# A change to a kernel

A Trainium2 kernel in raw Bass. Each change is traced through the code before it is run; then its result is given, and at the end why.

## The inputs

From the reference program:

~~~python
kernel_name = 'mk_gnn_resnorm_d2_gnn_r8_156d92'
~~~

The reference program's inputs, by name, type and shape:

~~~text
x: float32 [6250, 128]
src: int32 [106250]
dst: int32 [106250]
L0_gnn_W_in: float32 [128, 256]
L0_gnn_b_in: float32 [256]
L0_gnn_router_W: float32 [3, 512, 8]
L0_gnn_router_b: float32 [3, 8]
L0_gnn_weak_W: float32 [3, 4, 256, 256]
L0_gnn_weak_b: float32 [3, 4, 256]
L0_gnn_strong_W1: float32 [3, 4, 256, 512]
L0_gnn_strong_b1: float32 [3, 4, 512]
L0_gnn_strong_W2: float32 [3, 4, 512, 256]
L0_gnn_strong_b2: float32 [3, 4, 256]
L0_gnn_conf_W: float32 [3, 256, 1]
L0_gnn_conf_b: float32 [3, 1]
L0_gnn_W_out: float32 [256, 128]
L0_gnn_b_out: float32 [128]
L1_gnn_W1: float32 [128, 128]
L1_gnn_a_src1: float32 [4, 32]
L1_gnn_a_dst1: float32 [4, 32]
L1_gnn_b1: float32 [128]
L1_gnn_W2: float32 [128, 128]
L1_gnn_a_src2: float32 [1, 128]
L1_gnn_a_dst2: float32 [1, 128]
L1_gnn_b2: float32 [128]
~~~

## The kernel

This version passes the check below. Parts that the changes do not touch are left out, as marked.

~~~python
import concourse.bass as bass
from concourse import mybir
from contextlib import ExitStack
F32 = mybir.dt.float32
BF16 = mybir.dt.bfloat16
I32 = mybir.dt.int32
U32 = mybir.dt.uint32
ALU = mybir.AluOpType
ACT = mybir.ActivationFunctionType
AX = mybir.AxisListType
P = 128
N = 6250
E = 106250
GROUPS = -(-N // P)
# ... lines 15 to 18 left out
IN, H, LAYERS = 128, 256, 3
# ... lines 20 to 22 left out
HEADS, HID = 4, 32
HC = HID + 1
GW = HEADS * HC + HEADS
SLOTS = 4
RING = 32
UNITS = RING // SLOTS
GSLOTS = 8
GUNITS = RING // GSLOTS
LEAST = 8
RUN = 64
COLS = GROUPS * RUN + RUN
SMAX = E + GROUPS * LEAST + 2 * RING
# ... lines 35 to 40 stand in the diff
SROWS = 64
SCOLS = ET // SROWS
DCHUNK = 13
EARLY_X = 6
EARLY = (TEAMS - 1) * TEAM
LOWEST = -1.5e38
DUMMY_SCORE = -1.0e38
EPS_LN = 1e-5
EPS_GAT = 1e-16
# ... lines 50 to 52 left out
def gnn_kernel(nc, x, src, dst, W_in, b_in, router_W, router_b, weak_W, weak_b, strong_W1, strong_b1,
# ... lines 54 to 56 left out
    with ctx:
        def sb(name, shape, dt=F32):
            return ctx.enter_context(nc.sbuf_tensor(name, shape, dt))
# ... lines 60 to 68 left out
        h_res = sb("h_res", [P, GROUPS, H])
        x_res = sb("x_res", [P, GROUPS, IN])
# ... lines 71 to 73 left out
        loop_on = sb("loop_on", [P, GROUPS])
        loop_cap = sb("loop_cap", [P, GROUPS])
        ring = sb("ring", [P, RING, H])
# ... lines 77 to 79 left out
        gunit_at = sb("gunit_at", [P, GROUPS + 1], I32)
# ... lines 81 to 84 left out
        ad = [sb(f"ad{i}", [P, GROUPS, HEADS]) for i in range(2)]
        wbuf = sb("wbuf", [P, 10240])
        run_raw = wbuf[:, 0:GROUPS * RUN].bitcast(I32).rearrange("p (g k) -> p g k", k=RUN)
        slots_sb = wbuf[:, GROUPS * RUN:GROUPS * RUN + COLS].bitcast(I32)
        dst_rows = wbuf[:, 0:GROUPS * P].rearrange("p (g e) -> p g e", e=P)
        d_at = GROUPS * RUN + COLS
        bucket1h = wbuf[:, d_at:d_at + GROUPS * P // 2].bitcast(BF16).rearrange("p (g b) -> p g b", b=P)
        wk_w = wbuf[:, 0:2048].rearrange("p (k n) -> p k n", k=2)
        w1_w = wbuf[:, 2048:6144].rearrange("p (k s n) -> p k s n", k=2, s=NS)
        w2_w = wbuf[:, 6144:10240].rearrange("p (c s n) -> p c s n", c=4, s=NS)
# ... lines 95 to 100 stand in the diff
        ones_b = sb("ones_b", [P, P], BF16)
        ones_row = sb("ones_row", [1, P])
        dummy_score = sb("dummy_score", [1, HEADS])
        ring_flat = ring[:].rearrange("p a b -> p (a b)")
        bias_f, bias_s = (ring_flat[:, i * LAYERS * NS * H:(i + 1) * LAYERS * NS * H] for i in range(2))
        strong_parts = ring_flat[:, 2 * LAYERS * NS * H:2 * LAYERS * NS * H + LAYERS * NS * H // 2].bitcast(BF16)
        z_at = d_at + GROUPS * P // 2
        hist = wbuf[0:GROUPS, z_at:z_at + 3 * P].rearrange("p (a n) -> p a n", n=P)
# ... lines 109 to 140 left out
        gat_w = [sb(f"gat_w{i}", [P, P + 2 * HEADS]) for i in range(2)]
        gat_a = [sb(f"gat_a{i}", [P, 2 * HEADS]) for i in range(2)]
        gat_b = [sb(f"gat_b{i}", [P, P]) for i in range(2)]
# ... lines 144 to 146 left out
        h_flat = h_team_t[:].rearrange("p k n -> p (k n)")
        part = sb("part", [P, H])
        agg_flat = agg_team_t[:].rearrange("p k n -> p (k n)")
# ... lines 150 to 163 left out
        w_in = agg_flat[:, 4 * P:4 * P + H]
        b_in_r = agg_flat[0:1, 4 * P + H:4 * P + 2 * H]
        dummy_row = h_flat[0:1, 0:H]
        deg_n, bkt_count, bkt_sum, bkt_base = (part[:, i * GROUPS:(i + 1) * GROUPS] for i in range(4))
        off_all = part[:, 4 * GROUPS:5 * GROUPS + 1]
        off_n = off_all[:, 0:GROUPS]
        room = [t[:].rearrange("p c n -> p (c n)") for t in strong]
        lo1h = room[0][0:SROWS, 0:SCOLS * P // 2].bitcast(BF16).rearrange("p (t n) -> p t n", n=P)
        hi1h = room[0][0:SROWS, SCOLS * P // 2:SCOLS * P // 2 + (SCOLS * GROUPS + 1) // 2].bitcast(BF16)[:, 0:SCOLS * GROUPS].rearrange("p (t n) -> p t n", n=GROUPS)
        sample, lo_i = (room[1][0:SROWS, i * SCOLS:(i + 1) * SCOLS].bitcast(I32) for i in range(2))
        lo_b, hi_b = (room[1][0:SROWS, (2 + i) * SCOLS:(3 + i) * SCOLS].bitcast(BF16)[:, 0:SCOLS] for i in range(2))
        row_f, in_row = (room[1][:, P + i * GROUPS:P + (i + 1) * GROUPS] for i in range(2))
        row_at = room[1][:, P + 2 * GROUPS:P + 3 * GROUPS].bitcast(I32)
# ... lines 177 to 183 stand in the diff
        top_at = sb("top_at", [P, TEAM, 8], U32)
        top_f = sb("top_f", [P, TEAM, 2])
        ex_in = sb("ex_in", [P, TEAM, 2])
        ex = sb("ex", [P, TEAM, 2])
# ... lines 188 to 206 stand in the diff
        ps_weak = [bank("ps_weak_a"), bank("ps_weak_b")]
        ps_gate = bank("ps_gate")
        ps_wide = ctx.enter_context(nc.psum_tensor("ps_wide", [P, 3 * 512], F32))
        ps_moe, ps_tr, ps_sum = (ps_wide[:, i * 512:(i + 1) * 512] for i in range(3))
        terms = ps_wide[:, 0:(GSLOTS + 1) * HEADS * HC].rearrange("p (s h c) -> p s h c", h=HEADS, c=HC)
        ps_mo = [ps_gate, ps_moe]
        ps_team = [ps_tr, ps_sum]
        s_const, s_ints, s_par, s_xin, s_dummy, s_wts = (sem(n) for n in (
# ... lines 215 to 227 left out
        ggathered = [sem(f"ggathered{u}") for u in range(GUNITS)]
        garrived, gring_free = sem("garrived"), sem("gring_free")
        staged = [sem(f"staged{h}") for h in range(2)]
        half_begun, arrived, round_gathered, ring_free, table_done = (sem(n) for n in (
# ... lines 232 to 239 left out
        hout_ready, houtT_ready, houtT_copied, b_out_ready, z_ready, var_ready, rstd_ready = (sem(n) for n in (
            "hout_ready", "houtT_ready", "houtT_copied", "b_out_ready", "z_ready", "var_ready", "rstd_ready"))
        x1_ready, x1T_ready, x1T_copied, row_ready, row_done = (sem(n) for n in (
            "x1_ready", "x1T_ready", "x1T_copied", "row_ready", "row_done"))
        shift_ready, p_ready, neg_ready, nexp_ready, z_done = (sem(n) for n in (
# ... lines 245 to 249 left out
        def span_of(eng, g, table):
            return (eng.value_load(table[0:1, bass.ds(g, 1)], min_val=0, max_val=SMAX),
                    eng.value_load(table[0:1, bass.ds(g + 1, 1)], min_val=1, max_val=SMAX))
# ... lines 253 to 257 left out
        def _(sp):
            with nc.allow_non_contiguous_dma(reason="each 128th of the targets"):
                sp.dma_start(sample, dst.rearrange("(p t e) -> p t e", t=SCOLS, e=P)[:, :, 0]).then_inc(s_ints, 16)
            sp.dma_start(x_res[:], x.rearrange("(g p) n -> p g n", p=P)).then_inc(s_xin, 16)
# ... lines 262 to 273 left out
            with nc.allow_non_contiguous_dma(reason="a few columns of weights"):
# ... lines 275 to 283 left out
                for k, (a_s, a_d) in enumerate(((a_src1, a_dst1), (a_src2, a_dst2))):
                    for h in range(HEADS):
                        rows = slice(HID * h, HID * h + HID) if k == 0 else slice(0, P)
# ... lines 287 to 292 left out
            for t in gat_tab:
                sp.dma_start(t[DUMMY:DUMMY + 1, 0:GW - HEADS], dummy_row[:, 0:GW - HEADS]).then_inc(s_dummy, 16)
                sp.dma_start(t[DUMMY:DUMMY + 1, GW - HEADS:GW], dummy_score[:, :]).then_inc(s_dummy, 16)
            def keep_h0(b):
                n = min(BATCH, GROUPS - b * BATCH)
                sp.wait_ge(s_h0s, b * 2 + (n + 1) // 2)
                sp.dma_start(hidden_tab[0][b * BATCH * P:(b * BATCH + n) * P, :].rearrange("(j p) n -> p j n", p=P),
                             h_res[:, b * BATCH:b * BATCH + n, :]).then_inc(s_h0st, 16)
# ... lines 301 to 307 left out
            for row in PART_ROWS:
                sp.dma_start(wk_parts[row + 1:row + 2, :, :].rearrange("p l n -> p (l n)"), strong_parts[row:row + 1, :]).then_inc(s_strong_parts, 16)
# ... lines 310 to 314 left out
            total = all_slots(sp)
            bodies = total // RING
            for r in range(LAYERS + 2):
# ... lines 318 to 335 left out
                with sp.Fori(1, bodies) as i:
                    for half in range(2):
                        if r < LAYERS:
                            sp.wait_ge(arrived, bodies * (UNITS * r) + i * UNITS + (r + 1 - UNITS + (half + 1) * UNITS // 2))
                        else:
                            k = r - LAYERS
                            sp.wait_ge(garrived, bodies * (GUNITS * k) + i * GUNITS + (k + 1 - GUNITS + (half + 1) * GUNITS // 2))
# ... lines 343 to 346 left out
        def _(pool):
# ... lines 348 to 362 left out
            nc.gpsimd.affine_select(out=ident[:], in_=ident[:], compare_op=ALU.not_equal, fill=1.0,
                                    base=0, pattern=[[-1, P]], channel_multiplier=1)
            nc.gpsimd.affine_select(out=tri[:], in_=tri[:], compare_op=ALU.is_gt, fill=0.0,
                                    base=0, pattern=[[1, P]], channel_multiplier=-1)
            nc.gpsimd.affine_select(out=up_one, in_=up_one, compare_op=ALU.not_equal, fill=1.0,
                                    base=-1, pattern=[[-1, P]], channel_multiplier=1)
# ... lines 369 to 409 left out
            with pool.If(most > RUN):
                pool.wait_ge(s_slotst, 16)
                pool.wait_ge(s_slotst_rest, 16)
                with pool.Fori(0, GROUPS) as g:
                    c0, c1 = span_of(pool, g, cum_full)
# ... lines 415 to 417 left out
                    with pool.Fori(c0, c1) as c:
# ... lines 419 to 435 left out
                        with nc.allow_non_contiguous_dma(reason="one column"):
                            pool.dma_start(slot_tab[:, bass.ds(c, 1)], long_raw[:]).then_inc(s_longst, 16)
# ... lines 438 to 442 left out
            total = all_slots(pool)
            bodies = total // RING
            for r in range(LAYERS + 2):
# ... lines 446 to 462 left out
                def attention_rows(i):
                    for b in range(RING):
                        open_half(b, bodies * LAYERS + i)
                        if b % GSLOTS == SLOTS // 2:
                            pool.wait_ge(gring_free, i * GUNITS + (b // GSLOTS + 2))
                            pool.wait_ge(ggathered[(b // GSLOTS - 1) % GUNITS], i * (16 * GSLOTS) + 16 * GSLOTS)
                            pool.sem_inc(garrived, 1)
                        gather(b).then_inc(ggathered[b // GSLOTS], 16)
# ... lines 471 to 481 left out
                else:
                    pool.wait_ge(ggathered[GUNITS - 1], bodies * (16 * GSLOTS * (r - LAYERS + 1)) + 16 * GSLOTS)
                    pool.sem_inc(garrived, 1)
                pool.sem_inc(round_gathered, 1)
                if r == LAYERS - 1:
                    pool.wait_ge(agg_ready, LAYERS * BATCHES)
                    for g in range(GROUPS):
                        pool.indirect_dma_start(out=x_ring[:, g, :], out_offset=None, in_=x,
                                                in_offset=bass.IndirectOffsetOnAxis(ap=perm[:, g, 0:1], axis=0))\
                            .then_inc(ggathered[GUNITS - 1] if g < GSLOTS else x_landed[(g - GSLOTS) // (3 * TEAM)], 16)
                for g in range(GROUPS):
                    ids = bass.IndirectOffsetOnAxis(ap=perm[:, g, 0:1], axis=0)
                    if r < LAYERS - 1:
                        pool.wait_ge(h_done, r * BATCHES + g // TEAM + 1)
                        pool.indirect_dma_start(out=hidden_tab[r + 1], out_offset=ids, in_=h_res[:, g, :], in_offset=None)\
                            .then_inc(table_done, 16)
                    elif r < LAYERS + 1:
                        pool.wait_ge(row_done, (r - LAYERS + 1) * GROUPS + g + 1)
                        pool.indirect_dma_start(out=gat_tab[r - LAYERS + 1], out_offset=ids, in_=gat_rows[:, g, :], in_offset=None)\
                            .then_inc(table_done, 16)
                    else:
                        pool.wait_ge(z_done, g + 1)
# ... lines 504 to 508 left out
        def _(dve):
# ... lines 510 to 540 left out
            for c, landed in enumerate(row_landed):
                those = slice(c * DCHUNK, min(c * DCHUNK + DCHUNK, GROUPS))
                count = min(DCHUNK, GROUPS - c * DCHUNK)
# ... lines 544 to 560 left out
            nc.vector.tensor_tensor(bucket1h, iota_b[:].unsqueeze(1).to_broadcast([P, GROUPS, P]),
                                    bucket[:].unsqueeze(2).to_broadcast([P, GROUPS, P]), ALU.is_equal).then_inc(s_bkt, 1)
# ... lines 563 to 574 left out
            for g in range(0, GROUPS, BATCH):
                n = min(BATCH, GROUPS - g)
                own = (ps_gate, ps_moe)[g // BATCH % 2][:, 0:n * P].rearrange("p (a b) -> p a b", b=P)
                dve.wait_ge(s_own, g + n)
                dve.drain()
                nc.vector.tensor_tensor(sort_tmp[:, 0:n, :], own, bucket1h[:, g:g + n, :], ALU.mult).then_inc(s_rank, n)
# ... lines 581 to 676 left out
            def compact(g):
                at = dve.value_load(cum_at[0:1, bass.ds(g, 1)], min_val=0, max_val=COLS - RUN)
# ... lines 679 to 685 left out
            total = all_slots(dve)
            all_of = total // SLOTS
            gall_of = total // GSLOTS
            used = dve.value_load(unit_at[0:1, GROUPS:GROUPS + 1], min_val=1, max_val=SMAX)
            gused = dve.value_load(gunit_at[0:1, GROUPS:GROUPS + 1], min_val=1, max_val=SMAX)
            def aggregate(r, q, j):
                g, n = q * TEAM + j, q + r * BATCHES
                c0, c1 = span_of(dve, g, unit_at)
                def rows(u):
                    return ring[:, bass.ds((u % UNITS) * SLOTS, SLOTS), :]
                first, last = all_of * r + c0, all_of * r + c1
# ... lines 697 to 699 left out
                dve.wait_ge(arrived, first + (r + 2))
                nc.vector.tensor_tensor(wide_s, rows(first), from_cur[:].unsqueeze(2).to_broadcast([P, SLOTS, H]), ALU.mult).then_inc(ring_free, 1)
                with dve.Fori(first + 1, last) as u:
                    dve.drain()
                    dve.wait_ge(arrived, u + (r + 2))
                    nc.vector.tensor_tensor(wide_s, wide_s, rows(u), ALU.add).then_inc(ring_free, 1)
# ... lines 706 to 728 left out
            def add_strong(r, q, s, size):
# ... lines 730 to 733 left out
                last = nc.vector.tensor_tensor(hq, hq, scaled[s][:, 0:size, :], ALU.add).then_inc(mo_added, 1)
                if s == NS - 1:
                    dve.drain().then_inc(h_done, 1)
            def add_weak(r, q, j, size):
# ... lines 738 to 742 left out
                nc.vector.tensor_tensor(part[:], experts[:, 0:H], experts[:, H:2 * H], ALU.add).then_inc(weak_added, 1 if size == TEAM else TEAM)
# ... lines 744 to 780 left out
            def residual(b):
                part_of = slice(b * BATCH, min(b * BATCH + BATCH, GROUPS))
                if b < 2:
                    dve.wait_ge(ggathered[GUNITS - 1], 16 * GSLOTS)
# ... lines 785 to 795 left out
            def variances(first, last):
                dve.drain()
                nc.vector.tensor_scalar(ln_r[:, 0, first:last], ln_mv[:, first:last, 1], EPS_LN, None, ALU.add).then_inc(var_ready, 1)
            def normalize(b):
                if b == 0:
                    dve.wait_ge(rstd_ready, 1)
                for g in of_batch(b):
                    nc.vector.tensor_scalar(x_ring[:, g, :], x_ring[:, g, :], ln_mv[:, g, 0:1], ln_r[:, 2, g:g + 1],
                                            ALU.subtract, ALU.mult).then_inc(x1_ready, 1)
            dve.wait_ge(s_hperm, 16 * GROUPS)
            for r in range(LAYERS):
                def step(q, size, after, tail=True, meanwhile=()):
                    def gather_next(j):
                        if j < after:
                            done = aggregate(r, q + 1, j)
                            if j == after - 1:
                                done.then_inc(agg_ready, 1)
# ... lines 813 to 830 left out
                for j in range(TEAM):
                    done = aggregate(r, 0, j)
                done.then_inc(agg_ready, 1)
# ... lines 834 to 838 left out
                if r == LAYERS - 1:
                    variances(0, EARLY)
# ... lines 841 to 845 left out
            variances(EARLY, GROUPS)
            for b in range(2, TEAMS - 1):
                normalize(b)
            dve.wait_ge(rstd_ready, 2)
            normalize(TEAMS - 1)
            normalize(TEAMS)
            dve.drain()
            nc.vector.tensor_copy(x_res[:], x_ring).then_inc(x_kept, 1)
            nc.vector.tensor_tensor(from_cut, iota[:, 0:GSLOTS].unsqueeze(1).to_broadcast([P, GROUPS, GSLOTS]),
                                    gcut[:, 0:GROUPS].unsqueeze(2).to_broadcast([P, GROUPS, GSLOTS]), ALU.is_lt)
            nc.vector.tensor_tensor(to_cut, iota[:, 0:GSLOTS].unsqueeze(1).to_broadcast([P, GROUPS, GSLOTS]),
                                    gcut[:, 1:GROUPS + 1].unsqueeze(2).to_broadcast([P, GROUPS, GSLOTS]), ALU.is_ge)
            dve.drain()
# ... lines 859 to 880 stand in the diff
                    nc.vector.tensor_reduce(m_new[:], score[:].rearrange("p s h -> p h s"), AX.X, ALU.max)
# ... lines 882 to 982 stand in the diff
            nc.scalar.activation(b1_t[:], ps_weak[0][:, 0:LAYERS * NS * 4], ACT.Copy)
            act.drain().then_inc(s_prepP, 1)
            for k in range(2):
                act.wait_ge(s_prepP, 3 + 4 * k)
                nc.scalar.activation(gat_wt[:], ps_weak[0][:, 128:256], ACT.Copy)
                act.drain().then_inc(s_prepP, 1)
                act.wait_ge(s_prepP, 5 + 4 * k)
                nc.scalar.activation(gat_w[k][:, P:P + 2 * HEADS], ps_weak[1][:, 0:2 * HEADS], ACT.Copy)
                act.drain().then_inc(s_prepP, 1)
            def natural_t(b):
                n = min(BATCH, GROUPS - b * BATCH)
                act.wait_ge(s_xT, b + 1)
                nc.scalar.activation(x_nat_t[b % 2][:, 0:n * P], ps_weak[b % 2][:, 0:n * P], ACT.Copy).then_inc(s_xTs, 1)
            def natural_h(b):
                for half in range(2):
                    g = b * BATCH + 2 * half
                    n = min(2, GROUPS - g)
                    if n > 0:
                        act.wait_ge(s_h0, b * 2 + half + 1)
                        nc.scalar.activation(h_res[:, g:g + n, :].rearrange("p j n -> p (j n)"), ps_w1[half][:, 0:n * H], ACT.Copy).then_inc(s_h0s, 1)
# ... lines 1003 to 1008 left out
            with act.Fori(0, GROUPS // 2) as i:
                at = act.value_load(cum_at[0:1, bass.ds(i * 2 + 1, 1)], min_val=0, max_val=COLS - RUN)
                act.wait_ge(s_compact, i * 2 + 2)
                nc.scalar.activation(slots_sb[:, bass.ds(at, RUN)], run_raw[:, bass.ds(i * 2 + 1, 1), :].rearrange("p a k -> p (a k)"),
                                     ACT.Copy).then_inc(s_compact, 1)
            def take_h(r, q, size):
# ... lines 1015 to 1022 left out
                nc.scalar.activation(h_cur4[:, 0:size, :], h_res[:, bass.ds(q * TEAM, size), :], ACT.Copy).then_inc(hcur_ready, 1)
            def take_t(r, q, size, half):
# ... lines 1025 to 1027 left out
                nc.scalar.activation(into[:, half % 2, 0:size * P], ps_team[half % 2][:, 0:size * P], ACT.Copy).then_inc(tr_copied, 1)
# ... lines 1029 to 1037 left out
            def gate_exp(r, q, size):
                act.wait_ge(top_ready, q + (r * BATCHES + 1))
                nc.scalar.activation(ex[:, 0:size, :], ex_in[:, 0:size, :], ACT.Exp).then_inc(exp_ready, 1)
            def relu(r, q, size, s):
                n = q + r * BATCHES
                w(act, w2_ready, n * 2 * NS + 2 * (s - 1))
                for c in range(4):
                    k = (r * NS + s) * 4 + c
                    act.wait_ge(w1_ready, n * 16 + (s * 4 + c + 1))
                    nc.scalar.activation(strong[s % 2][:, c, 0:size * P], ps_w1[c % 2][:, 0:size * P], ACT.Relu, bias=b1_t[:, k:k + 1]).then_inc(relu_ready, 1)
# ... lines 1048 to 1066 left out
            def take_state(r, q, size):
                act.wait_ge(h_done, q + (r * BATCHES + 1))
                nc.scalar.activation(scaled_d[:, 0:size, :], h_res[:, bass.ds(q * TEAM, size), :], ACT.Copy).then_inc(hout_ready, 1)
            def take_state_t(q, size):
                for k in range(2):
                    act.wait_ge(houtT_ready, q * 2 + (k + 1))
                    nc.scalar.activation(state_t[:, k, 0:size * P], ps_team[k][:, 0:size * P], ACT.Copy).then_inc(houtT_copied, 1)
            def take_z(q, size):
                act.wait_ge(b_out_ready, q + 1)
                nc.scalar.activation(h_res[:, bass.ds((q + 1) * TEAM - TEAM, size), 0:IN], ps_tr[:, 0:size * IN].rearrange("p (j n) -> p j n", n=IN),
                                     ACT.Copy).then_inc(z_ready, 1)
# ... lines 1078 to 1119 left out
            def all_rstd(count, first, last):
                act.wait_ge(var_ready, count)
                nc.scalar.activation(ln_r[:, 1, first:last], ln_r[:, 0, first:last], ACT.Ln)
                act.drain()
                nc.scalar.activation(ln_r[:, 2, first:last], ln_r[:, 1, first:last], ACT.Exp, scale=-0.5).then_inc(rstd_ready, 1)
            def batch_operand(b):
                n = min(BATCH, GROUPS - b * BATCH)
                act.wait_ge(x1T_ready, b * BATCH + n)
                nc.scalar.activation(h_team_t[:, b % 2, 0:n * P], ps_team[b % 2][:, 0:n * P], ACT.Copy).then_inc(x1T_copied, n)
            def batch_rows(b):
                for half in range(2):
                    g = b * BATCH + 2 * half
                    n = min(2, GROUPS - g)
                    if n > 0:
                        act.wait_ge(row_ready, g + n)
                        made = (ps_w1, ps_weak)[b % 2][half][:, 0:n * (P + 2 * HEADS)].rearrange("p (j n) -> p j n", n=P + 2 * HEADS)
                        nc.scalar.activation(gat_rows[:, g:g + n, 0:HEADS * HC].rearrange("p j (h c) -> p j h c", c=HC)[:, :, :, 0:HID],
                                             made[:, :, 0:P].rearrange("p j (h c) -> p j h c", c=HID), ACT.Copy)
                        nc.scalar.activation(gat_rows[:, g:g + n, GW - HEADS:GW], made[:, :, P:P + HEADS], ACT.Copy)
                        nc.scalar.activation(ad[0][:, g:g + n, :], made[:, :, P + HEADS:P + 2 * HEADS], ACT.Copy)
                        act.drain().then_inc(row_done, n)
            all_rstd(1, 0, EARLY)
            take_state(LAYERS - 1, TEAMS, 1)
            take_state_t(TEAMS, 1)
            take_z(TEAMS, 1)
            batch_operand(0)
            for b in range(BATCHES):
                if b == 2:
                    all_rstd(2, EARLY, GROUPS)
# ... lines 1149 to 1192 stand in the diff
            pe.wait_ge(s_const, 1)
            pe.wait_ge(s_1h, 1)
            for t in range(SCOLS):
                last = mm(ps_sum[0:GROUPS, 0:P], hi1h[:, t, :], lo1h[:, t, :], start=t == 0, stop=t == SCOLS - 1)
            last.then_inc(s_hist, 1)
            pe.wait_ge(s_tot, 1)
            mm(ps_sum[0:GROUPS, 256:257], tri[0:GROUPS, 0:GROUPS], hist[:, 1, P - 1:P], start=True, stop=True).then_inc(s_pre, 1)
            pe.wait_ge(s_off, 1)
            nc.tensor.transpose(ps_tr[:, P:P + GROUPS], hist[:, 2, :], ident[0:GROUPS, 0:GROUPS]).then_inc(s_offT, 1)
            pe.wait_ge(s_par, 16 * PAR_DMAS)
            nc.tensor.transpose(ps_weak[0][:, 0:LAYERS * NS * 4], b1_rows[:], ident[0:LAYERS * NS * 4, 0:LAYERS * NS * 4]).then_inc(s_prepP, 1)
            for k in range(2):
                pe.wait_ge(s_prepP, 2 + 4 * k)
                nc.tensor.transpose(ps_weak[0][:, 128:256], gat_w[k][:, 0:P], ident[:]).then_inc(s_prepP, 1)
                pe.wait_ge(s_prepP, 4 + 4 * k)
                mm(ps_weak[1][:, 0:2 * HEADS], gat_wt[:], gat_a[k][:], start=True, stop=True).then_inc(s_prepP, 1)
# ... lines 1209 to 1232 left out
            mm(ps_tr[:, 0:GROUPS], wrap, off_all[:, 1:GROUPS + 1], start=False, stop=True).then_inc(s_next, 1)
# ... lines 1234 to 1238 left out
            mm(ps_sum[:, 128:129], tri[:], bkt_sum[:, GROUPS - 1:GROUPS], start=True, stop=True).then_inc(s_below, 1)
            pe.wait_ge(s_base, 1)
            for g in range(GROUPS):
                own = (ps_gate, ps_moe)[g // BATCH % 2][:, g % BATCH * P:(g % BATCH + 1) * P]
                w(pe, s_rank, (g // BATCH - 1) * BATCH)
                mm(own, bkt_base[:, g:g + 1].to_broadcast([P, P]), ident[:], start=True, stop=False)
                mm(own, tri_b[:], bucket1h[:, g, :], start=False, stop=True).then_inc(s_own, 1)
# ... lines 1246 to 1250 left out
            nc.tensor.transpose(ps_tr[0:GROUPS, 256:384], deg_p[:], ident[:]).then_inc(s_degT, 1)
            pe.wait_ge(s_kmax, 1)
            mm(ps_sum[:, 128:128 + GROUPS + 1], kmax[:].to_broadcast([GROUPS, P]), tri[0:GROUPS, 0:GROUPS + 1], start=True, stop=True)
            nc.tensor.transpose(ps_sum[0:1, 256:256 + GROUPS], kmax[:], ident[0:GROUPS, 0:GROUPS]).then_inc(s_cumP, 1)
# ... lines 1255 to 1313 left out
            def turn_state(r, q, done, size):
                pe.wait_ge(hout_ready, done + 1)
# ... lines 1316 to 1320 left out
            def project(done, size):
                pe.wait_ge(houtT_copied, done * 2 + 2)
# ... lines 1323 to 1363 left out
            def batch_operand(b):
                n = min(BATCH, GROUPS - b * BATCH)
                pe.wait_ge(x1_ready, b * BATCH + n)
                if b == 0:
                    pe.wait_ge(z_ready, BATCHES)
                if b > 1:
                    pe.wait_ge(x1T_copied, (b - 1) * BATCH)
                for j in range(n):
                    last = nc.tensor.transpose(ps_team[b % 2][:, j * P:(j + 1) * P], x_ring[:, b * BATCH + j, :], ident[:])
                last.then_inc(x1T_ready, n)
            def batch_rows(b):
                n = min(BATCH, GROUPS - b * BATCH)
                pe.wait_ge(x1T_copied, b * BATCH + n)
                if b > 1:
                    pe.wait_ge(row_done, (b - 1) * BATCH)
                for j in range(n):
                    o = (ps_w1, ps_weak)[b % 2][j // 2][:, j % 2 * (P + 2 * HEADS):(j % 2 + 1) * (P + 2 * HEADS)]
                    mm(o, h_team_t[:, b % 2, j * P:(j + 1) * P], gat_w[0][:], start=True, stop=True).then_inc(row_ready, 1)
            batch_operand(0)
            for b in range(BATCHES):
# ... lines 1384 to 1404 stand in the diff
        'L1_gnn_a_src2', 'L1_gnn_a_dst2', 'L1_gnn_b2']
def kernel(**inputs):
    import numpy as np
    import concourse.bacc as bacc
    from concourse.bass_utils import run_bass_kernel_spmd
    nc = bacc.Bacc("TRN2", target_bir_lowering=False, num_devices=1)
    arrays, args = {}, []
    for name in _INS:
        a = np.ascontiguousarray(inputs[name])
        if name == "x":
            a = np.concatenate([a, np.zeros((NP - N, IN), a.dtype)])
        elif name == "src":
            a = np.concatenate([a, np.zeros(EP - E, a.dtype)])
        elif name == "dst":
# ... lines 1419 to 1421 left out
    args.append(nc.dram_tensor("out", (NP, IN), F32, kind="ExternalOutput").ap())
# ... lines 1423 to 1425 left out
~~~

## The check

Each version is built for the chip and then run in the instruction-level simulator with its race detector on. The run must end, and the outputs must be finite and agree with the reference within bounds. A version can fail by a data race, a semaphore race, a deadlock, NaN or inf, wrong values, a read of memory that it has not written, or a refusal by the build. The simulator fills memory that was never written with NaN and refuses most reads of bytes that still belong to an earlier tile. The race detector takes semaphore waits and drains, with what follows from them, as order. Queue order serves between TensorE's matmuls and transposes, except in the row-tile case below; on another engine it does not order a compute instruction's write after an earlier compute instruction's read, whatever the distance. It also counts as data races, when nothing orders them, two engines on one PSUM bank and 32-partition quadrant, reads included; two matmuls from different row tiles of one tiling mode into one bank and quadrant; and two Pool instructions in which different Q7 cores both read or both write the same 16 partitions, the cores being counted from each operand's start partition. A wait on an engine's compute instruction covers its earlier compute instructions. Most reads of SBUF or PSUM bytes last written under another tensor's name are refused, padding included.

## Change 1, to the kernel above

~~~diff
--- before.py
+++ after.py
@@ -35,6 +35,10 @@
 CAP = SMAX + RUN
 STRIDE = 12
 BATCH = 4
+GBATCH = 7
+GBATCHES = GROUPS // GBATCH
+CHUNKS = H // (GSLOTS * HEADS)
+PLAIN, LAST, FIRST = 5, 6, 7
 TEAM = 4
 TEAMS = GROUPS // TEAM
 BATCHES = TEAMS + 1
@@ -95,6 +99,8 @@
         from_cut = wbuf[:, GROUPS * GW:GROUPS * GW + GROUPS * GSLOTS].rearrange("p (g s) -> p g s", s=GSLOTS)
         to_cut = wbuf[:, GROUPS * (GW + GSLOTS):GROUPS * (GW + 2 * GSLOTS)].rearrange("p (g s) -> p g s", s=GSLOTS)
         gat_rows = h_res[:, :, 0:GW]
+        own_score = h_res[:, :, GW:GW + HEADS]
+        targets = h_res[:].rearrange("p g (c n) -> p (g c) n", n=GSLOTS * HEADS)
         iota = sb("iota", [P, P])
         iota_b = sb("iota_b", [P, P], BF16)
         ident = sb("ident", [P, P])
@@ -177,7 +183,9 @@
         x_nat_t = [scaled_d[:].rearrange("p j n -> p (j n)")[:, i * BATCH * P:(i + 1) * BATCH * P] for i in range(2)]
         sort_tmp = room[1][:, ET:ET + 4 * P].rearrange("p (a n) -> p a n", n=P)
         node, last_at = (room[1][:, ET + 4 * P + i * GROUPS:ET + 4 * P + (i + 1) * GROUPS] for i in range(2))
-        y, y_neg, y_exp = (room[1][:, i * P:(i + 1) * P] for i in range(3))
+        y = agg_flat[:, 0:GBATCH * P]
+        y_t = h_flat[:, 0:GBATCH * P]
+        y_neg, y_exp = (room[1][:, i * GBATCH * P:(i + 1) * GBATCH * P] for i in range(2))
         logit_t = sb("logit_t", [NE + 1, TEAM * P])
         logit = sb("logit", [P, TEAM, NE + 1])
         top = sb("top", [P, TEAM, 8])
@@ -188,19 +196,16 @@
         gate_n = sb("gate_n", [P, TEAM, 4])
         gate_ab = sb("gate_ab", [P, 2, TEAM, NE])
         gates = sb("gates", [P, TEAM, NE])
-        x1 = [agg_flat[:, i * IN:(i + 1) * IN] for i in range(2)]
-        x1_t = [agg_flat[:, (2 + i) * IN:(3 + i) * IN] for i in range(2)]
         ln_st = sb("ln_st", [P, TEAM, 6])
-        ln_of = sb("ln_of", [P, 2, 2])
+        gln_st = room[0][:, 0:GBATCH * 6].rearrange("p (j n) -> p j n", n=6)
+        gln_mv = room[0][:, 64:64 + GBATCH * 2].rearrange("p (j n) -> p j n", n=2)
+        gln_r = room[0][:, 128:128 + GBATCH * 3].rearrange("p (a j) -> p a j", j=GBATCH)
+        rden = room[0][:, 192:192 + GBATCH * HEADS].rearrange("p (j h) -> p j h", h=HEADS)
         ln_mv = sb("ln_mv", [P, GROUPS, 2])
         ln_r = sb("ln_r", [P, 3, GROUPS])
-        ad_inner = sb("ad_inner", [P, 2, GSLOTS, HEADS])
-        ad_cut = sb("ad_cut", [P, GSLOTS, HEADS])
         score = sb("score", [P, GSLOTS + 1, HEADS])
         m_new = sb("m_new", [P, HEADS])
         shifted = sb("shifted", [P, GSLOTS + 1, HEADS])
-        gacc = sb("gacc", [P, HEADS, HC])
-        rden = sb("rden", [P, HEADS])
         def bank(name):
             return ctx.enter_context(nc.psum_tensor(name, [P, 512], F32))
         ps_w1 = [bank("ps_w1a"), bank("ps_w1b")]
@@ -859,22 +864,35 @@
             nc.vector.tensor_scalar(from_cut, from_cut, 2.0 * DUMMY_SCORE, None, ALU.mult)
             nc.vector.tensor_scalar(to_cut, to_cut, 2.0 * DUMMY_SCORE, None, ALU.mult)
             dve.drain()
-            def moments(g):
-                dve.drain()
-                nc.vector.bn_stats(ln_st[:, 0, :], x_res[:, bass.ds(g, 1), :].rearrange("p a n -> p (a n)"))
-                dve.drain()
-                nc.vector.bn_aggr(ln_of[:, 0, :], ln_st[:, 0, :])
-                dve.drain()
-                nc.vector.tensor_copy(ln_mv[:, bass.ds(g, 1), :].rearrange("p a n -> p (a n)"), ln_of[:, 0, :])
+            def each_slot(a):
+                return a.unsqueeze(3).to_broadcast([P, GROUPS, GSLOTS, HEADS])
             for k in range(2):
                 r = LAYERS + k
+                def lay_out():
+                    dve.wait_ge(row_done, (k + 1) * GROUPS)
+                    target = ad[k][:].unsqueeze(2).to_broadcast([P, GROUPS, GSLOTS, HEADS])
+                    plain, last, first = (h_res[:, :, c * GSLOTS * HEADS:(c + 1) * GSLOTS * HEADS].rearrange("p g (s h) -> p g s h", h=HEADS)
+                                          for c in (PLAIN, LAST, FIRST))
+                    nc.vector.tensor_tensor(own_score, gat_rows[:, :, GW - HEADS:GW], ad[k][:], ALU.add)
+                    nc.vector.tensor_copy(plain, target)
+                    nc.vector.tensor_tensor(last, target, each_slot(to_cut), ALU.add)
+                    nc.vector.tensor_tensor(first, target, each_slot(from_cut), ALU.add)
+                    dve.drain()
+                    nc.vector.scalar_tensor_tensor(own_score, own_score, 0.2, own_score, ALU.mult, ALU.max)
+                    dve.drain()
+                    nc.vector.tensor_tensor(own_score, own_score, loop_cap[:].unsqueeze(2).to_broadcast([P, GROUPS, HEADS]), ALU.min)
+                    dve.wait_ge(table_done, 16 * GROUPS * (LAYERS + k))
+                    nc.vector.tensor_tensor(gat_rows[:, :, 0:HEADS * HC], gat_rows[:, :, 0:HEADS * HC],
+                                            loop_on[:].unsqueeze(2).to_broadcast([P, GROUPS, HEADS * HC]), ALU.mult)
+                    dve.drain()
                 def rows_of(unit):
                     return ring[:, bass.ds(unit % GUNITS * GSLOTS, GSLOTS), 0:GW]
-                def score_unit(unit, target):
+                def score_unit(unit, at):
                     dve.wait_ge(garrived, unit + (k + 2))
-                    nc.vector.tensor_tensor(score[:, 0:GSLOTS, :], rows_of(unit)[:, :, GW - HEADS:GW], target, ALU.add)
-                def inner(last):
-                    return ad_inner[:, bass.ds(last, 1), :, :].rearrange("p a s h -> p (a s) h")
+                    nc.vector.tensor_tensor(score[:, 0:GSLOTS, :], rows_of(unit)[:, :, GW - HEADS:GW],
+                                            targets[:, bass.ds(at, 1), :].rearrange("p a (s h) -> p (a s) h", h=HEADS), ALU.add)
+                def begin(g):
+                    nc.vector.tensor_copy(score[:, GSLOTS, :], own_score[:, bass.ds(g, 1), :].rearrange("p a h -> p (a h)"))
                 def leaky():
                     nc.vector.scalar_tensor_tensor(score[:, 0:GSLOTS, :], score[:, 0:GSLOTS, :], 0.2, score[:, 0:GSLOTS, :], ALU.mult, ALU.max)
                 def highest():
@@ -882,101 +900,115 @@
                 def shift():
                     nc.vector.tensor_tensor(shifted[:], score[:], m_new[:].unsqueeze(1).to_broadcast([P, GSLOTS + 1, HEADS]), ALU.subtract)
                     dve.drain().then_inc(shift_ready, 1)
-                    nc.vector.tensor_copy(score[:, GSLOTS, :], m_new[:])
-                def weigh(count, unit, frees=True):
+                def sums(g):
+                    return h_res[:, bass.ds(g, 1), 0:HEADS * HC].rearrange("p a n -> p (a n)")
+                def weigh(count, unit, g, frees=True):
                     p = ps_gate[:, 0:(GSLOTS + 1) * HEADS].rearrange("p (s h) -> p s h", h=HEADS)
                     dve.wait_ge(p_ready, count)
-                    nc.vector.tensor_tensor(terms[:, GSLOTS, :, :], gacc[:], p[:, GSLOTS, :].unsqueeze(2).to_broadcast([P, HEADS, HC]), ALU.mult)
+                    nc.vector.tensor_tensor(terms[:, GSLOTS, :, :], sums(g).rearrange("p (h c) -> p h c", c=HC),
+                                            p[:, GSLOTS, :].unsqueeze(2).to_broadcast([P, HEADS, HC]), ALU.mult)
                     last = nc.vector.tensor_tensor(terms[:, 0:GSLOTS, :, :], rows_of(unit)[:, :, 0:HEADS * HC].rearrange("p s (h c) -> p s h c", c=HC),
                                                    p[:, 0:GSLOTS, :].unsqueeze(3).to_broadcast([P, GSLOTS, HEADS, HC]), ALU.mult)
                     if frees:
                         last.then_inc(gring_free, 1)
-                def add_up():
-                    nc.vector.tensor_reduce(gacc[:].rearrange("p h c -> p (h c)"), terms[:].rearrange("p s h c -> p (h c) s"), AX.X, ALU.add)
-                def turn(done, g):
-                    ends, begins = done is not None, g is not None
-                    if begins:
-                        c0, c1 = span_of(dve, g, gunit_at)
-                        own = gat_rows[:, bass.ds(g, 1), :].rearrange("p a n -> p (a n)")
-                        target = ad[k][:, bass.ds(g, 1), :].rearrange("p a n -> p (a n)")
-                        dve.wait_ge(row_done, g + (k * GROUPS + 1))
-                        nc.vector.tensor_tensor(m_new[:], own[:, GW - HEADS:GW], target, ALU.add)
-                        nc.vector.tensor_copy(ad_inner[:, 0, :, :], target.unsqueeze(1).to_broadcast([P, GSLOTS, HEADS]))
-                        nc.vector.tensor_tensor(ad_inner[:, 1, :, :], target.unsqueeze(1).to_broadcast([P, GSLOTS, HEADS]),
-                                                to_cut[:, bass.ds(g, 1), :].rearrange("p a s -> p (a s)").unsqueeze(2).to_broadcast([P, GSLOTS, HEADS]),
-                                                ALU.add)
-                        nc.vector.tensor_tensor(ad_cut[:], target.unsqueeze(1).to_broadcast([P, GSLOTS, HEADS]),
-                                                from_cut[:, bass.ds(g, 1), :].rearrange("p a s -> p (a s)").unsqueeze(2).to_broadcast([P, GSLOTS, HEADS]),
-                                                ALU.add)
-                    dve.drain()
-                    if ends:
-                        nc.vector.tensor_scalar(rden[:], gacc[:, :, HID], EPS_GAT, None, ALU.add)
-                    if begins:
-                        nc.vector.scalar_tensor_tensor(m_new[:], m_new[:], 0.2, m_new[:], ALU.mult, ALU.max)
-                    dve.drain()
-                    if ends:
-                        nc.vector.reciprocal(rden[:], rden[:])
-                    if begins:
-                        nc.vector.tensor_scalar(score[:, GSLOTS, :], m_new[:], loop_cap[:, bass.ds(g, 1)], None, ALU.min)
-                        score_unit(gall_of * k + c0, ad_cut[:])
-                    dve.drain()
-                    if ends:
-                        nc.vector.tensor_tensor(y[:].rearrange("p (h c) -> p h c", c=HID), gacc[:, :, 0:HID],
-                                                rden[:].unsqueeze(2).to_broadcast([P, HEADS, HID]), ALU.mult)
-                    if begins:
-                        leaky()
-                    dve.drain()
-                    if ends:
-                        nc.vector.tensor_tensor(y[:], y[:], gat_b[k][:], ALU.add)
-                    if begins:
-                        highest()
-                        nc.vector.tensor_scalar(gacc[:].rearrange("p h c -> p (h c)"), own[:, 0:HEADS * HC], loop_on[:, bass.ds(g, 1)], None, ALU.mult)
-                    dve.drain()
-                    if ends and k == 0:
-                        nc.vector.tensor_scalar(y_neg[:], y[:], 0.0, None, ALU.min).then_inc(neg_ready, 1)
-                        nc.vector.tensor_scalar(y[:], y[:], 0.0, -1.0, ALU.max, ALU.add)
-                    elif ends:
-                        xg = x_res[:, bass.ds(done, 1), :].rearrange("p a n -> p (a n)")
-                        nc.vector.tensor_tensor(xg, y[:], xg, ALU.add)
-                    if begins:
-                        shift()
-                    if ends and k == 0:
-                        dve.drain()
-                        dve.wait_ge(nexp_ready, done + 1)
-                        dve.wait_ge(x1T_ready, done + GROUPS)
-                        nc.vector.tensor_tensor(x1[0][:], y[:], y_exp[:], ALU.add).then_inc(x1_ready, 1)
-                    elif ends:
-                        moments(done)
-                    return (c0, c1) if begins else None
+                def add_up(g):
+                    nc.vector.tensor_reduce(sums(g), terms.rearrange("p s h c -> p (h c) s"), AX.X, ALU.add)
+                base = gall_of * k
+                seen_of = (gused + GROUPS) * k
+                def first_turn():
+                    begin(0)
+                    score_unit(base, FIRST)
+                    dve.drain()
+                    leaky()
+                    dve.drain()
+                    highest()
+                    dve.drain()
+                    shift()
                 def units(c0, c1, g):
-                    seen = (gused + GROUPS) * k + g
-                    base = gall_of * k
+                    seen = seen_of + g
                     with dve.Fori(c0 + 1, c1 + 1) as q:
-                        score_unit(base + q, inner(q >= c1))
-                        weigh(seen + q, base + q + (GUNITS - 1))
+                        nc.vector.tensor_copy(score[:, GSLOTS, :], m_new[:])
+                        score_unit(base + q, g * CHUNKS + PLAIN + (q >= c1))
+                        weigh(seen + q, base + q + (GUNITS - 1), g)
                         dve.drain()
                         leaky()
-                        add_up()
+                        add_up(g)
                         dve.drain()
                         highest()
                         dve.drain()
                         shift()
-                    weigh(seen + c1 + 1, base + c1, False)
-                    dve.drain()
-                    add_up()
-                units(*turn(None, 0), 0)
-                with dve.Fori(0, GROUPS - 1) as i:
-                    units(*turn(i, i + 1), i + 1)
-                turn(GROUPS - 1, None)
+                def turn(c0, g):
+                    begin(g)
+                    score_unit(base + c0, g * CHUNKS + FIRST)
+                    weigh(seen_of + g + c0, base + c0, g - 1, False)
+                    dve.drain()
+                    leaky()
+                    add_up(g - 1)
+                    dve.drain()
+                    highest()
+                    dve.drain()
+                    shift()
+                def groups(first, last):
+                    with dve.Fori(first, last) as g:
+                        c0, c1 = span_of(dve, g, gunit_at)
+                        turn(c0, g)
+                        units(c0, c1, g)
+                def finish(b):
+                    those = slice(b * GBATCH, (b + 1) * GBATCH)
+                    total = h_res[:, those, 0:HEADS * HC].rearrange("p j (h c) -> p j h c", c=HC)
+                    nc.vector.tensor_scalar(rden, total[:, :, :, HID], EPS_GAT, None, ALU.add)
+                    dve.drain()
+                    nc.vector.reciprocal(rden, rden)
+                    if k == 0:
+                        nc.vector.memset(total[:, :, :, HID], 1.0)
+                        dve.wait_ge(x1T_ready, GROUPS + b * GBATCH)
+                    dve.drain()
+                    nc.vector.tensor_tensor(y.rearrange("p (j h c) -> p j h c", h=HEADS, c=HID), total[:, :, :, 0:HID],
+                                            rden.unsqueeze(3).to_broadcast([P, GBATCH, HEADS, HID]), ALU.mult)
+                    dve.drain()
+                    rows = y.rearrange("p (j n) -> p j n", n=P)
+                    nc.vector.tensor_tensor(rows, rows, gat_b[k][:].unsqueeze(1).to_broadcast([P, GBATCH, P]), ALU.add)
+                    dve.drain()
+                    if k == 0:
+                        nc.vector.tensor_scalar(y_neg, y, 0.0, None, ALU.min).then_inc(neg_ready, 1)
+                        nc.vector.tensor_scalar(y, y, 0.0, -1.0, ALU.max, ALU.add)
+                        dve.drain()
+                        dve.wait_ge(nexp_ready, b + 1)
+                        nc.vector.tensor_tensor(y, y, y_exp, ALU.add).then_inc(x1_ready, GBATCH)
+                        return
+                    nc.vector.tensor_tensor(rows, rows, x_res[:, those, :], ALU.add)
+                    dve.drain()
+                    for j in range(GBATCH):
+                        nc.vector.bn_stats(gln_st[:, j, :], rows[:, j, :])
+                    dve.drain()
+                    for j in range(GBATCH):
+                        nc.vector.bn_aggr(gln_mv[:, j, :], gln_st[:, j, :])
+                    dve.drain()
+                    nc.vector.tensor_scalar(gln_r[:, 0, :], gln_mv[:, :, 1], EPS_LN, None, ALU.add).then_inc(var_ready, 1)
+                    nc.vector.tensor_tensor(rows, rows, gln_mv[:, :, 0].unsqueeze(2).to_broadcast([P, GBATCH, P]), ALU.subtract)
+                    dve.drain()
+                    dve.wait_ge(rstd_ready, b + 3)
+                    nc.vector.tensor_tensor(x_res[:, those, :], rows, gln_r[:, 2, :].unsqueeze(2).to_broadcast([P, GBATCH, P]), ALU.mult)\
+                        .then_inc(z_done, GBATCH)
+                lay_out()
+                first_turn()
+                units(0, dve.value_load(gunit_at[0:1, 1:2], min_val=1, max_val=SMAX), 0)
+                for b in range(GBATCHES):
+                    nxt = (b + 1) * GBATCH
+                    groups(b * GBATCH + 1, nxt)
+                    if nxt < GROUPS:
+                        c0, c1 = span_of(dve, nxt, gunit_at)
+                        turn(c0, nxt)
+                        finish(b)
+                        units(c0, c1, nxt)
+                weigh(seen_of + GROUPS + gused, base + gused, GROUPS - 1, False)
+                dve.drain()
+                add_up(GROUPS - 1)
+                dve.drain()
+                finish(GBATCHES - 1)
                 with dve.Fori(gall_of * k + gused, gall_of * (k + 1)) as q:
                     dve.wait_ge(garrived, q + (k + 2))
                     dve.sem_inc(gring_free, 1)
-            variances(0, GROUPS)
-            dve.wait_ge(rstd_ready, 3)
-            with dve.Fori(0, GROUPS) as g:
-                xg = x_res[:, bass.ds(g, 1), :].rearrange("p a n -> p (a n)")
-                nc.vector.tensor_scalar(xg, xg, ln_mv[:, bass.ds(g, 1), 0:1].rearrange("p a n -> p (a n)"), ln_r[:, 2, bass.ds(g, 1)],
-                                        ALU.subtract, ALU.mult).then_inc(z_done, 1)
         @block.scalar
         def _(act):
             act.wait_ge(s_prepP, 1)
@@ -1149,44 +1181,47 @@
                 if b + 1 < BATCHES:
                     batch_operand(b + 1)
                 batch_rows(b)
-            def table_operand(k, g, odd):
-                act.wait_ge(x1T_ready, g + (k * GROUPS + 1))
-                nc.scalar.activation(x1_t[odd][:], ps_w1[odd][:, 0:P], ACT.Copy).then_inc(x1T_copied, 1)
-            def table_row(k, g, odd):
-                act.wait_ge(row_ready, g + (k * GROUPS + 1))
-                row = gat_rows[:, bass.ds(g, 1), :].rearrange("p a n -> p (a n)")
-                nc.scalar.activation(row[:, 0:HEADS * HC].rearrange("p (h c) -> p h c", c=HC)[:, :, 0:HID],
-                                     ps_weak[odd][:, 0:P].rearrange("p (h c) -> p h c", c=HID), ACT.Copy)
-                nc.scalar.activation(row[:, GW - HEADS:GW], ps_weak[odd][:, P:P + HEADS], ACT.Copy)
-                nc.scalar.activation(ad[k][:, bass.ds(g, 1), :].rearrange("p a n -> p (a n)"), ps_weak[odd][:, P + HEADS:P + 2 * HEADS], ACT.Copy)
-                act.drain().then_inc(row_done, 1)
             gused = act.value_load(gunit_at[0:1, GROUPS:GROUPS + 1], min_val=1, max_val=SMAX)
-            def weights(k, g):
-                c0, c1 = span_of(act, g, gunit_at)
-                seen = (gused + GROUPS) * k + g
-                with act.Fori(seen + c0, seen + c1 + 1) as q:
+            def weights(k, b):
+                def turns_until(g):
+                    if g < GROUPS:
+                        return act.value_load(gunit_at[0:1, g:g + 1], min_val=1, max_val=SMAX) + (g + 1)
+                    return gused + GROUPS
+                seen = (gused + GROUPS) * k
+                first = seen + turns_until(b * GBATCH) if b else seen
+                with act.Fori(first, seen + turns_until((b + 1) * GBATCH)) as q:
                     act.wait_ge(shift_ready, q + 1)
                     nc.scalar.activation(ps_gate[:, 0:(GSLOTS + 1) * HEADS], shifted[:].rearrange("p s h -> p (s h)"), ACT.Exp).then_inc(p_ready, 1)
-            def elu_exp(g):
-                act.wait_ge(neg_ready, g + 1)
-                nc.scalar.activation(y_exp[:], y_neg[:], ACT.Exp).then_inc(nexp_ready, 1)
-            weights(0, 0)
-            elu_exp(0)
-            weights(0, 1)
-            table_operand(1, 0, 0)
-            act.wait_ge(table_done, 16 * GROUPS * LAYERS)
-            with act.Fori(2, GROUPS) as g:
-                elu_exp(g - 1)
-                weights(0, g)
-                table_row(1, g - 2, 0)
-                table_operand(1, g - 1, 0)
-            elu_exp(GROUPS - 1)
-            table_row(1, GROUPS - 2, 0)
-            table_operand(1, GROUPS - 1, 0)
-            table_row(1, GROUPS - 1, 0)
-            with act.Fori(0, GROUPS) as g:
-                weights(1, g)
-            all_rstd(3, 0, GROUPS)
+            def elu_exp(b):
+                act.wait_ge(neg_ready, b + 1)
+                nc.scalar.activation(y_exp, y_neg, ACT.Exp).then_inc(nexp_ready, 1)
+            def table_operands(b):
+                act.wait_ge(x1T_ready, GROUPS + (b + 1) * GBATCH)
+                nc.scalar.activation(y_t[:, 0:4 * P], ps_w1[0][:], ACT.Copy)
+                nc.scalar.activation(y_t[:, 4 * P:GBATCH * P], ps_w1[1][:, 0:(GBATCH - 4) * P], ACT.Copy).then_inc(x1T_copied, GBATCH)
+            def table_rows(b):
+                act.wait_ge(row_ready, GROUPS + (b + 1) * GBATCH)
+                for j, n, made in ((0, 3, ps_weak[0]), (3, 3, ps_weak[1]), (6, 1, ps_gate[:, 256:512])):
+                    g = b * GBATCH + j
+                    made = made[:, 0:n * (P + 2 * HEADS)].rearrange("p (j n) -> p j n", n=P + 2 * HEADS)
+                    nc.scalar.activation(gat_rows[:, g:g + n, 0:HEADS * HC].rearrange("p j (h c) -> p j h c", c=HC)[:, :, :, 0:HID],
+                                         made[:, :, 0:P].rearrange("p j (h c) -> p j h c", c=HID), ACT.Copy)
+                    nc.scalar.activation(gat_rows[:, g:g + n, GW - HEADS:GW], made[:, :, P:P + HEADS], ACT.Copy)
+                    nc.scalar.activation(ad[1][:, g:g + n, :], made[:, :, P + HEADS:P + 2 * HEADS], ACT.Copy)
+                act.drain().then_inc(row_done, GBATCH)
+            def batch_rstd(b):
+                act.wait_ge(var_ready, b + 3)
+                nc.scalar.activation(gln_r[:, 1, :], gln_r[:, 0, :], ACT.Ln)
+                act.drain()
+                nc.scalar.activation(gln_r[:, 2, :], gln_r[:, 1, :], ACT.Exp, scale=-0.5).then_inc(rstd_ready, 1)
+            for b in range(GBATCHES):
+                weights(0, b)
+                elu_exp(b)
+                table_operands(b)
+                table_rows(b)
+            for b in range(GBATCHES):
+                weights(1, b)
+                batch_rstd(b)
         @block.tensor
         def _(pe):
             mm = nc.tensor.matmul
@@ -1384,21 +1419,21 @@
                 if b + 1 < BATCHES:
                     batch_operand(b + 1)
                 batch_rows(b)
-            def table_operand(k, g, odd, before):
-                n = g + k * GROUPS
-                pe.wait_ge(x1_ready, n + 1)
-                if before:
-                    pe.wait_ge(x1T_copied, n + 1 - before)
-                nc.tensor.transpose(ps_w1[odd][:, 0:P], x1[odd][:], ident[:]).then_inc(x1T_ready, 1)
-            def table_row(k, g, odd, before):
-                n = g + k * GROUPS
-                pe.wait_ge(x1T_copied, n + 1)
-                if before:
-                    pe.wait_ge(row_done, n + 1 - before)
-                mm(ps_weak[odd][:, 0:P + 2 * HEADS], x1_t[odd][:], gat_w[k][:], start=True, stop=True).then_inc(row_ready, 1)
-            with pe.Fori(0, GROUPS) as g:
-                table_operand(1, g, 0, 1)
-                table_row(1, g, 0, 1)
+            def table_operands(b):
+                pe.wait_ge(x1_ready, GROUPS + (b + 1) * GBATCH)
+                for j in range(GBATCH):
+                    last = nc.tensor.transpose(ps_w1[j // 4][:, j % 4 * P:(j % 4 + 1) * P], y[:, j * P:(j + 1) * P], ident[:])
+                last.then_inc(x1T_ready, GBATCH)
+            def table_rows(b):
+                pe.wait_ge(x1T_copied, GROUPS + (b + 1) * GBATCH)
+                pe.wait_ge(row_done, GROUPS + b * GBATCH)
+                for j in range(GBATCH):
+                    made = (ps_weak[0], ps_weak[1], ps_gate[:, 256:512])[j // 3]
+                    last = mm(made[:, j % 3 * (P + 2 * HEADS):(j % 3 + 1) * (P + 2 * HEADS)], y_t[:, j * P:(j + 1) * P], gat_w[1][:], start=True, stop=True)
+                last.then_inc(row_ready, GBATCH)
+            for b in range(GBATCHES):
+                table_operands(b)
+                table_rows(b)
 _INS = ['x', 'src', 'dst', 'L0_gnn_W_in', 'L0_gnn_b_in', 'L0_gnn_router_W', 'L0_gnn_router_b', 'L0_gnn_weak_W', 'L0_gnn_weak_b',
         'L0_gnn_strong_W1', 'L0_gnn_strong_b1', 'L0_gnn_strong_W2', 'L0_gnn_strong_b2', 'L0_gnn_conf_W', 'L0_gnn_conf_b',
         'L0_gnn_W_out', 'L0_gnn_b_out', 'L1_gnn_W1', 'L1_gnn_a_src1', 'L1_gnn_a_dst1', 'L1_gnn_b1', 'L1_gnn_W2',
~~~

### Trace

1. Hunks in order.
 - Constants: GBATCH 7, GBATCHES 49 // 7 = 7, CHUNKS 256 // 32 = 8, PLAIN/LAST/FIRST 5/6/7.
 - Views of `h_res`: `own_score` (columns 136 to 139) and `targets` ([P, 392, 32]).
 - `y` in `agg_flat`, `y_t` in `h_flat`, `y_neg`/`y_exp` in `room[1]`.
 - `gln_*` and `rden` in `room[0]`; `gacc`, `ad_inner`, `ad_cut`, `ln_of` and `x1` go.
 - Vector: `lay_out`, `first_turn`, `units`, `turn`, `finish`; running sums move into `h_res[:, g, 0:132]`; semaphores `row_done`, `table_done`, `x1T_ready`, `neg_ready`, `x1_ready`, `z_done`, `var_ready`, `rstd_ready`.
 - Scalar: `weights(k, b)` per batch, `elu_exp`, `table_operands`, `table_rows`, `batch_rstd`.
 - Tensor: seven transposes into `ps_w1`, seven matmuls into `ps_weak[0]`, `ps_weak[1]` and `ps_gate[:, 256:512]`.

2. Sizes of the views. `b_in_r` reaches column 4·128 + 512 = 1024 of `agg_flat`, so `y` at 0:896 fits. `batch_operand` slices `h_team_t[:, b % 2, 0:n * P]` with n up to 4, so `h_flat` has room for 896. `strong` holds four chunks of up to 512 columns, 2048 in all; `y_neg` and `y_exp` take 1792, and the last small view in `room[0]` ends at 192 + 28 = 220. In `h_res`, rows use 0:136, own scores 136:140, and chunks 5, 6, 7 use 160:256. No overlap.

3. Does `lay_out` spoil rows that DMA still reads? The in-place multiply by `loop_on` on columns 0:132 follows `dve.wait_ge(table_done, 16 * GROUPS * (LAYERS + k))`. Two hidden-table rounds plus the first attention table give 3·49 scatters, so 16·147 for k = 0, and 16·196 for k = 1. Both are the full counts. The writes before that wait touch columns 136 and up, which the scatter of 0:136 does not read. This closes.

4. The ones column. Sums now overwrite column HID of each head. `finish` reads `total[:, :, :, HID]` into `rden`, drains, takes the reciprocal, then `memset(..., 1.0)` for k = 0. Scalar later writes only columns 0:HID of each head. The later scatter waits for `row_done`, which follows `x1_ready`, itself after several drains past the memset. The ones are back in time.

5. Count of shifts. `first_turn` gives shift 1. Group 0 weighs with count q for q = 1..c1 and ends at 1 + c1 shifts. `turn(c0, 1)` weighs with `seen_of + 1 + c0`, exactly the shifts so far, and makes one more. Group 1's first `units` trip weighs with 1 + c0 + 1, again what exists. The final weigh uses `GROUPS + gused`. On Scalar, `turns_until(g)` is gunit[g] + g + 1, so batch 0 runs through the shift made by turn 7, and the last batch ends at gused + 49. The counts match.

6. Does `finish(b)` deadlock? Vector runs turn(7), whose shift Scalar serves inside `weights(0, 0)`; then `neg_ready` 1, `elu_exp(0)`, `nexp_ready` 1, `x1_ready` 49 + 7 = 56. Tensor waits for 56 and transposes; `x1T_ready` 56; Scalar copies; `x1T_copied` 56; Tensor waits `row_done` 49, then multiplies. For b = 6 the values are `x1_ready` 98 and `row_done` 91. Vector waits for nothing from the table rows until `lay_out` of k = 1 asks `row_done` 98. No cycle.

7. Reuse of buffers. `y` for batch b is written after `x1T_ready` 49 + 7b, so the earlier transposes have finished. `y_t` is rewritten after Scalar waited for the previous `row_ready`. `y_neg` is rewritten after the previous `nexp_ready`. `score`, `m_new` and the sums have a drain between each dependent pair in `turn` and `units`.

8. `ps_gate` has a new writer. Can Tensor's write to `ps_gate[:, 256:512]` meet Vector's use of the same bank? Scalar writes the weights to `ps_gate[:, 0:36]`, and Vector reads them in `weigh` through `p = ps_gate[:, 0:(GSLOTS + 1) * HEADS]`. `bank` makes a [P, 512] F32 tensor, 2 KiB per partition, so both column ranges lie in one bank. The Trainium skill, page PSUM, states that two engines on one bank and quadrant at once collide, even at disjoint columns and even for two reads.

9. Run b = 0. Vector: `turn(c0, 7)`, `finish(0)` ending in `.then_inc(x1_ready, GBATCH)`, then `units(c0, c1, 7)`. The first trip, q = c0 + 1, does `dve.wait_ge(p_ready, seen_of + 7 + c0 + 1)`. That is the shift of turn 7. Scalar raised it in `weights(0, 0)`, before `elu_exp(0)`, so it was met before `finish(0)` could end. Vector then reads `ps_gate` for both multiplies, with `garrived` the only other wait. Tensor, after `x1_ready` 56, `x1T_copied` 56 and `row_done` 49, issues j = 6 with `made = ps_gate[:, 256:512]`.

10. Does any wait order these two? Tensor's waits point back to `finish(0)` and to Scalar's operand copy, not to the first `weigh` of `units`. Vector's waits in `units` point to `p_ready` from before `elu_exp(0)` and to gathered rows. Only the second trip needs a `p_ready` that Scalar gives in `weights(0, 1)`, after `table_rows(0)`. So the first trip's reads are open against the matmul write. They are equally open against Scalar's read of `ps_gate[:, 256:512]` in `table_rows(0)`, because `row_ready` carries nothing from Vector after `finish(0)`.

11. Could group 7's loop be empty, or the old placement save it? Vector's `units` runs c1 − c0 trips; the first trip exists wherever a group crosses a unit of 8 slots. With 106250 edges over 49 groups of 128 nodes, a node averages 17 edges, far above one unit, and the case repeats for b = 0 to 5. The removed code kept table rows in `ps_weak[odd]` and operands in `ps_w1[odd]`, away from `ps_gate`, so this sharing is new.

12. Remaining places. In k = 1, `var_ready` takes values 3 to 9 against `b + 3`, and `rstd_ready` likewise, after the two early raises. `gln_r` is read after that wait, and `z_done` rises by 7 after each scaled batch. `terms` needs 9·132 = 1188 of 1536 columns, in the three `ps_wide` banks, not in `ps_gate`. These close.

13. Weighing. Layout, counts and waits elsewhere hold. The finding of steps 8 to 10 is an unordered pair on one PSUM bank, Tensor write and Scalar read against Vector read, present by structure in each of six batches. The forecast is a data race reported by the detector, at the first layer's first finished batch.

Verdict before the run: it fails with a data race (chance of passing: 5 in 100).

### Result

The version failed with a data race.

~~~text
PsumBankConflict: PSUM bank conflict (core 0): PE WRITE(ps_gate) and the earlier DVE READ(ps_gate) both use PSUM bank 4, partitions 0-31, and nothing orders them: the earlier instruction is DVE instruction #3769 and engine PE is only synchronized with DVE instructions through #3765.
Prior Instruction I-9851 : DVE TensorTensor out=[dt.float32@ps_wide_set:[[1536, 128], [1, 1056]]] in=[dt.float32@ring_set:R[DVE_tmp_9862][[8192, 128], [256, 8], [1, 132]], dt.float32@ps_gate_set:[[512, 128], [1, 32], [0, 33]]] op=AluOpType.mult  update:S[gring_free]++1
Current Instruction I-19538 :  PE Matmult out=[dt.float32@ps_gate_set+256:[[512, 128], [1, 136]]] in=[dt.float32@gat_w1_set:[[136, 128], [1, 136]], dt.float32@h_team_t_set+768:[[1024, 128], [1, 128]]] start_tensor_calc=True stop_tensor_calc=True tile_size=(128, 128) tile_position=(0, 0)  update:S[row_ready]+=7
~~~

## Trying a fix

Steps 8 to 10 found it. The message's DVE #3769 is `weigh`'s multiply by `ps_gate[:, 0:36]`; the Matmult at `ps_gate_set+256` is row j = 6, and PE knows DVE only through #3765. Every bank of `ps_wide` holds `terms`, so row j = 6 needs `ps_w1[0]`, already emptied by `table_operands`.

~~~diff
--- before.py
+++ after.py
@@ -1202,5 +1202,5 @@
             def table_rows(b):
                 act.wait_ge(row_ready, GROUPS + (b + 1) * GBATCH)
-                for j, n, made in ((0, 3, ps_weak[0]), (3, 3, ps_weak[1]), (6, 1, ps_gate[:, 256:512])):
+                for j, n, made in ((0, 3, ps_weak[0]), (3, 3, ps_weak[1]), (6, 1, ps_w1[0])):
                     g = b * GBATCH + j
                     made = made[:, 0:n * (P + 2 * HEADS)].rearrange("p (j n) -> p j n", n=P + 2 * HEADS)
@@ -1429,5 +1429,5 @@
                 pe.wait_ge(row_done, GROUPS + b * GBATCH)
                 for j in range(GBATCH):
-                    made = (ps_weak[0], ps_weak[1], ps_gate[:, 256:512])[j // 3]
+                    made = (ps_weak[0], ps_weak[1], ps_w1[0])[j // 3]
                     last = mm(made[:, j % 3 * (P + 2 * HEADS):(j % 3 + 1) * (P + 2 * HEADS)], y_t[:, j * P:(j + 1) * P], gat_w[1][:], start=True, stop=True)
                 last.then_inc(row_ready, GBATCH)
~~~

The matmul follows `x1T_copied`, so Scalar's copies have left `ps_w1[0]`. Scalar's read of the row precedes `act.drain()` and the next `elu_exp`; `nexp_ready` and `x1_ready` carry that order to the next transposes. Vector touches neither `ps_w1` nor `ps_weak` here, and `ps_gate` keeps only Scalar and Vector. No count changes. The remaining risk is a fault in the second attention layer that the early stop hid. Chance of passing: 87 in 100.

The patched version passed the check.

The pass confirms that moving row j = 6 to `ps_w1[0]` cures the fault; the patched version was not run on a chip. Batching is kept, no wait is added, and no other printed place needs mending. Two corrections: the multiply at #3769 reads `p[:, 0:GSLOTS, :]`, columns 0:32, not "`ps_gate[:, 0:36]`"; and "needs `ps_w1[0]`" is too strong, since `ps_w1[1]` is emptied by the same wait.

## Why change 1 failed

The deciding rule goes by bank and 32-partition quadrant, not by column; it stands in the message and on the Trainium skill's PSUM page. Before the change the table rows were in `ps_weak[odd]`, a bank that Vector does not read in this phase, so no wait against `weigh` was needed. That page has overlapping accesses raise `PSUM_COLLISION` and mostly return wrong data to readers, so a chip would be harmed whenever the two overlap (not run).

The trace in hindsight. The trace's forecast was right. Steps 8 to 10 decided it: one bank, and a first trip whose `p_ready` predates the matmul.

Step 6 is false in "Vector waits for nothing from the table rows until `lay_out`": Scalar runs `weights(0, 1)` and `elu_exp(1)` after `table_rows(0)`, so later `p_ready` and `nexp_ready` values carry that dependence, as step 10 itself says of `p_ready`. There is still no cycle, since `table_rows(0)` needs nothing later from Vector.

Step 4 is false in "Scalar later writes only columns 0:HID of each head": it also writes columns 132 to 135 of each row; the ones stay intact.

The Scalar read of `ps_gate` in step 10 is open too, though the message names only the Tensor write; the patched version removes both.

To carry over. When a change places a result in spare columns of a PSUM bank, look for waits that order each access to it against every read or write that another engine makes in the same bank and 32-partition quadrant; separate columns do not separate a bank. Check a loop's first trip after a handoff with care, since its wait may already have been met before the handoff.
